# A change to a kernel

A Trainium2 kernel in raw Bass. Each change is traced through the code before it is run; then its result is given, and at the end why.

## The inputs

The reference program's inputs, by name, type and shape:

~~~text
x: float32 [32, 32, 256]
itok_B_0_7: int32 [32]
fside_8xS_0: float32 [8, 32]
L0_cond_weights: float32 [8, 32, 32]
L0_ffn_gate_w: float32 [256, 768]
L0_ffn_up_w: float32 [256, 768]
L0_ffn_down_w: float32 [768, 256]
L0_ffn_gate_scale: float32 [768]
L0_ffn_up_scale: float32 [768]
L0_ffn_down_scale: float32 [256]
~~~

## The kernel

This version passes the check below.

~~~python
from contextlib import ExitStack
import concourse.bass as bass
from concourse import mybir
ALU = mybir.AluOpType
ACT = mybir.ActivationFunctionType
BF16 = mybir.dt.bfloat16
F32 = mybir.dt.float32
F32R = mybir.dt.float32r
I32 = mybir.dt.int32
U32 = mybir.dt.uint32
P = 128
def adaln_ffn(
    nc: bass.Bass,
    x: bass.AP,
    subjects: bass.AP,
    consts: bass.AP,
    weights: bass.AP,
    down_scale: bass.AP,
    out: bass.AP,
):
    B, C, T = out.shape
    D = C
    N = 8
    J = P // C
    G = B // J
    KC = T // P
    IC = weights.shape[0]
    HALVES = 2
    TOK = B * D // HALVES
    GH = G // HALVES
    GU = 2 * KC * P
    WCOL = GU + T
    STEPS = IC * HALVES
    LAG = 2
    SLOTS = 4
    BITS = 3
    PAIRS = N // 2
    LAST = 2
    LO_ROW = 32
    WARM = (8, 2, 1, 1)
    STEP = [(i, n) for i in range(IC - 3) for n in range(HALVES)] + [(i, n) for n in range(HALVES)
                                                                     for i in range(IC - 3, IC)]
    HALF_DONE = [max(s for s, (_, m) in enumerate(STEP) if m == n) for n in range(HALVES)]
    assert TOK == 512 and B * C == G * P and weights.shape[2] == WCOL
    EXPONENT = 0x7F800000
    LEAST = 2.0 ** -6
    BELOW = 1.0 - 2.0 ** -15
    SHIFT = 2.0 ** (23 - 3)
    BIAS = N * D
    SCALES = BIAS + D
    CONSTS = SCALES + 2 * IC
    FLAT = G
    out_rows = out.rearrange("(g j) c t -> (j c) g t", j=J)
    with ExitStack() as ctx:
        def sb(name, shape, dt=F32):
            return ctx.enter_context(nc.sbuf_tensor(name, shape, dt))
        def ps(name, shape):
            return ctx.enter_context(nc.psum_tensor(name, shape, F32))
        def sem(name):
            return ctx.enter_context(nc.semaphore(name))
        x_sb = sb("x_sb", [P, G, T])
        subj_i = sb("subj_i", [P, G + B], I32)
        const_in = sb("const_in", [P, CONSTS])
        cond_rep = const_in[:, 0:BIAS].rearrange("p (q e d) -> p q e d", e=2, d=D)
        bias_in = const_in[:, BIAS:BIAS + D]
        scale_col = const_in[:, SCALES:CONSTS]
        down_sc = sb("down_sc", [P, T])
        w_in = sb("w_in", [P, IC, WCOL])
        w_big = sb("w_big", [P, IC, WCOL])
        w_q = sb("w_q", [P, IC, WCOL], F32R)
        bit_of = sb("bit_of", [P, BITS], I32)
        iota_p = sb("iota_p", [P, 1])
        big_least = sb("big_least", [P, 1])
        warm = sb("warm", [P, P], BF16)
        ones_f = sb("ones_f", [P, P])
        ones_r = sb("ones_r", [P, P], F32R)
        pick_b = sb("pick_b", [P, B])
        cond_bd = sb("cond_bd", [P, G, P])
        bits_sb = sb("bits_sb", [P, BITS - 1, G], I32)
        bias_r = sb("bias_r", [P, D], F32R)
        bias_tok = sb("bias_tok", [P, B, D], F32R)
        h_hi = sb("h_hi", [P, HALVES, KC, TOK], F32R)
        h_lo = sb("h_lo", [P, HALVES, KC, TOK], F32R)
        silu = sb("silu", [P, 2, TOK])
        fuse = sb("fuse", [P, SLOTS, TOK])
        f_hi = sb("f_hi", [P, SLOTS, TOK], F32R)
        f_lo = sb("f_lo", [P, SLOTS, TOK], F32R)
        y_sc = sb("y_sc", [P, G, T])
        res = sb("res", [P, G, T])
        acc = ps("acc", [P, 4, 512])
        gu = ps("gu", [P, 2, 2, 512])
        gu_flat = gu.rearrange("p s w c -> p (s w c)")
        warm_ps = gu[:, 0, 0]
        tree = [gu_flat[:, at:at + 512].rearrange("p (q g d) -> p q g d", g=GH, d=D) for at in (512 + 256, 3 * 512)]
        bits = [acc[:, 3, 0:G].bitcast(I32), bits_sb[:, 0], bits_sb[:, 1]]
        subj_in = sem("subj_in")
        const_ld = sem("const_ld")
        down_sc_ld = sem("down_sc_ld")
        x_ld = [sem(f"x_ld{n}") for n in range(HALVES)]
        w_ld = [sem(f"w_ld{i}") for i in range(IC)]
        warm_set = sem("warm_set")
        iota_made = sem("iota_made")
        ones_set = sem("ones_set")
        least_set = sem("least_set")
        bit_set = sem("bit_set")
        bd_zeroed = sem("bd_zeroed")
        bits_made = sem("bits_made")
        bias_pick_made = sem("bias_pick_made")
        tree_even = [sem(f"tree_even{n}") for n in range(HALVES)]
        tree_level = [sem(f"tree_level{n}") for n in range(HALVES)]
        cond_placed = [sem(f"cond_placed{n}") for n in range(HALVES)]
        bias_hi_made = sem("bias_hi_made")
        bias_lo_made = sem("bias_lo_made")
        bias_placed = sem("bias_placed")
        ones_made = sem("ones_made")
        h_made = sem("h_made")
        h_hi_made = sem("h_hi_made")
        h_lo_made = sem("h_lo_made")
        quant_power = sem("quant_power")
        quant_big = sem("quant_big")
        sum_dve = sem("sum_dve")
        sum_pool = sem("sum_pool")
        quant_dve = sem("quant_dve")
        quant_pool = sem("quant_pool")
        gate_made = sem("gate_made")
        up_made = sem("up_made")
        silu_made = sem("silu_made")
        fuse_made = sem("fuse_made")
        f_hi_made = sem("f_hi_made")
        f_lo_made = sem("f_lo_made")
        down_made = sem("down_made")
        y_made = sem("y_made")
        y_scaled = sem("y_scaled")
        res_dve = sem("res_dve")
        res_pool = sem("res_pool")
        stored = sem("stored")
        block = ctx.enter_context(nc.Block())
        GATE = KC * P
        BIGS = ((0, 0, GU), (1, 0, WCOL), (0, GU, WCOL)) + tuple((i, 0, WCOL) for i in range(2, IC))
        DVE_PIECES = ((0, 0, GATE),) + tuple((i, 0, WCOL) for i in range(2, IC))
        POOL_PIECES = ((0, GATE, GU), (1, 0, GU), (0, GU, WCOL), (1, GU, WCOL))
        def big_count(i, lo):
            return 1 + [b for b, (t, l, h) in enumerate(BIGS) if t == i and l <= lo < h][0]
        def wait_quant(eng, i, lo):
            for pieces, done in ((DVE_PIECES, quant_dve), (POOL_PIECES, quant_pool)):
                for e, (t, l, h) in enumerate(pieces):
                    if t == i and l <= lo < h:
                        eng.wait_ge(done, e + 1)
        @block.sync
        def _(sp):
            def load_x(n):
                sp.dma_start(x_sb[:, n * GH:(n + 1) * GH], x[n]).then_inc(x_ld[n], 16)
            def load_w(i):
                sp.dma_start(w_in[:, i], weights[i]).then_inc(w_ld[i], 16)
            sp.dma_start(const_in[:], consts).then_inc(const_ld, 16)
            load_x(0)
            load_w(0)
            load_x(1)
            for i in range(1, IC):
                load_w(i)
            sp.dma_start(down_sc[:], down_scale.partition_broadcast(P)).then_inc(down_sc_ld, 16)
            for m0, m1, pool_tiles, dve_tiles in ((0, 2, 1, 1), (2, 4, 2, 2), (4, 5, 3, 2), (5, 7, 4, 3), (7, 8, 4, 4)):
                sp.wait_ge(res_pool, pool_tiles)
                sp.wait_ge(res_dve, dve_tiles)
                sp.dma_start(out_rows[:, m0:m1], res[:, m0:m1]).then_inc(stored, 16)
            sp.wait_ge(stored, 16 * 5)
        @block.scalar
        def _(act):
            act.dma_start(subj_i[:], subjects).then_inc(subj_in, 16)
            def big(b):
                i, lo, hi = BIGS[b]
                act.wait_ge(quant_power, 1 + max(i, 0 if b == 0 else 1))
                nc.scalar.activation(w_big[:, i, lo:hi], w_big[:, i, lo:hi], ACT.Relu, bias=big_least[:],
                                     scale=BELOW * SHIFT).then_inc(quant_big, 1)
            nc.scalar.preload_act_table(ACT.Silu)
            act.wait_ge(const_ld, 16)
            nc.scalar.copy(tree[0][:, 2:PAIRS], cond_rep[:, 2:PAIRS, 0].unsqueeze(2).to_broadcast([P, 2, GH, D])
                           ).then_inc(tree_even[0], 1)
            nc.scalar.copy(tree[1], cond_rep[:, :, 0].unsqueeze(2).to_broadcast([P, PAIRS, GH, D])
                           ).then_inc(tree_even[1], 1)
            def place(n):
                groups = slice(n * GH, (n + 1) * GH)
                act.wait_ge(tree_level[n], BITS)
                for j in range(0, 2):
                    rows = slice(j * C, (j + 1) * C)
                    nc.scalar.copy(cond_bd[rows, groups, j * D:(j + 1) * D],
                                   tree[n][rows, 0]).then_inc(cond_placed[n], 1)
            def high_of_h(n, k):
                act.wait_ge(h_made, KC * n + k + 1)
                nc.scalar.copy(h_hi[:, n, k], acc[:, KC * n + k]).then_inc(h_hi_made, 1)
            act.wait_ge(bd_zeroed, 1)
            act.wait_ge(least_set, 1)
            place(0)
            big(0)
            high_of_h(0, 0)
            place(1)
            high_of_h(0, 1)
            big(1)
            high_of_h(1, 0)
            big(2)
            high_of_h(1, 1)
            def silu_of(s):
                act.wait_ge(gate_made, s + 1)
                if s >= 2:
                    act.wait_ge(fuse_made, s - 1)
                i = STEP[s][0]
                nc.scalar.activation(silu[:, s % 2], gu[:, s % 2, 0], ACT.Silu,
                                     scale=scale_col[:, i:i + 1]).then_inc(silu_made, 1)
            def round_of(s, cols, count):
                act.wait_ge(fuse_made, count)
                if s >= SLOTS:
                    act.wait_ge(down_made, s - SLOTS + 1)
                nc.scalar.copy(f_hi[:, s % SLOTS, cols], fuse[:, s % SLOTS, cols]).then_inc(f_hi_made, 1)
            for s in range(STEPS):
                silu_of(s)
                if s < STEPS - 1:
                    round_of(s, slice(0, TOK), s + 1)
                if s < 2:
                    big(s + 3)
                elif s in (3, 4):
                    big(s + 2)
            for q in range(LAST):
                round_of(STEPS - 1, slice(q * TOK // LAST, (q + 1) * TOK // LAST), STEPS + q)
        @block.gpsimd
        def _(pool):
            nc.gpsimd.iota(iota_p[:], [[0, 1]], base=0, channel_multiplier=1,
                           allow_small_or_imprecise_dtypes=True).then_inc(iota_made, 1)
            pool.wait_ge(iota_made, 1)
            nc.gpsimd.iota(iota_p[LO_ROW:2 * LO_ROW], [[0, 1]], base=0, channel_multiplier=1,
                           allow_small_or_imprecise_dtypes=True).then_inc(iota_made, 1)
            pool.wait_ge(iota_made, 2)
            pool.wait_ge(const_ld, 16)
            nc.gpsimd.tensor_copy(bias_r[:], bias_in).then_inc(bias_hi_made, 1)
            pool.wait_ge(bias_hi_made, 1)
            nc.gpsimd.tensor_tensor(bias_r[LO_ROW:2 * LO_ROW], bias_in[LO_ROW:2 * LO_ROW],
                                    bias_r[LO_ROW:2 * LO_ROW].bitcast(F32), ALU.subtract).then_inc(bias_lo_made, 1)
            pool.wait_ge(bias_pick_made, 1)
            pool.wait_ge(bias_lo_made, 1)
            for n in range(HALVES):
                batches = slice(n * TOK // D, (n + 1) * TOK // D)
                shape = [P, TOK // D, D]
                nc.gpsimd.tensor_tensor(bias_tok[:, batches], pick_b[:, batches].unsqueeze(2).to_broadcast(shape),
                                        bias_r[:].bitcast(F32).unsqueeze(1).to_broadcast(shape),
                                        ALU.mult).then_inc(bias_placed, 1)
            for e, (i, lo, hi) in enumerate(POOL_PIECES):
                pool.wait_ge(quant_big, big_count(i, lo))
                nc.gpsimd.tensor_tensor(w_in[:, i, lo:hi], w_in[:, i, lo:hi], w_big[:, i, lo:hi],
                                        ALU.add).then_inc(sum_pool, 1)
                pool.wait_ge(sum_pool, e + 1)
                nc.gpsimd.tensor_tensor(w_q[:, i, lo:hi], w_in[:, i, lo:hi], w_big[:, i, lo:hi],
                                        ALU.subtract).then_inc(quant_pool, 1)
            for m, scaled in ((1, 1), (2, 2), (4, 3), (5, 4)):
                pool.wait_ge(x_ld[m // GH], 16)
                pool.wait_ge(y_scaled, scaled)
                nc.gpsimd.tensor_tensor(res[:, m], y_sc[:, m], x_sb[:, m], ALU.add).then_inc(res_pool, 1)
        @block.vector
        def _(dve):
            def power(i, lo=0, hi=WCOL):
                dve.wait_ge(w_ld[i], 16)
                nc.vector.tensor_scalar(w_big[:, i, lo:hi].bitcast(U32), w_in[:, i, lo:hi].bitcast(U32), EXPONENT,
                                        0, ALU.bitwise_and, ALU.bitwise_or).then_inc(quant_power, 1)
            def add_big(e):
                i, lo, hi = DVE_PIECES[e]
                dve.wait_ge(quant_big, big_count(i, lo))
                nc.vector.tensor_tensor(w_in[:, i, lo:hi], w_in[:, i, lo:hi], w_big[:, i, lo:hi],
                                        ALU.add).then_inc(sum_dve, 1)
            def take_big(e):
                i, lo, hi = DVE_PIECES[e]
                dve.wait_ge(sum_dve, e + 1)
                nc.vector.tensor_tensor(w_q[:, i, lo:hi], w_in[:, i, lo:hi], w_big[:, i, lo:hi],
                                        ALU.subtract).then_inc(quant_dve, 1)
            nc.vector.memset(warm[:].bitcast(U32), 0).then_inc(warm_set, 1)
            nc.vector.memset(ones_f[:], 1.0).then_inc(ones_set, 1)
            nc.vector.memset(big_least[:], LEAST * SHIFT).then_inc(least_set, 1)
            for k in range(BITS):
                nc.vector.memset(bit_of[:, k:k + 1], 1 << k).then_inc(bit_set, 1)
            nc.vector.memset(cond_bd[:], 0.0).then_inc(bd_zeroed, 1)
            dve.wait_ge(ones_set, 1)
            nc.vector.tensor_copy(ones_r[:], ones_f[:]).then_inc(ones_made, 1)
            dve.wait_ge(subj_in, 16)
            dve.wait_ge(bit_set, BITS)
            nc.vector.tensor_tensor(bits[0], subj_i[:, 0:G], bit_of[:, 0:1].to_broadcast([P, G]),
                                    ALU.bitwise_and).then_inc(bits_made, 1)
            nc.vector.tensor_tensor(bits_sb[:], subj_i[:, 0:G].unsqueeze(1).to_broadcast([P, BITS - 1, G]),
                                    bit_of[:, 1:BITS].unsqueeze(2).to_broadcast([P, BITS - 1, G]),
                                    ALU.bitwise_and).then_inc(bits_made, 1)
            dve.wait_ge(iota_made, 2)
            nc.vector.tensor_tensor(pick_b[:], subj_i[:, FLAT:FLAT + B], iota_p[:].to_broadcast([P, B]),
                                    ALU.is_equal).then_inc(bias_pick_made, 1)
            def select(n):
                groups = slice(n * GH, (n + 1) * GH)
                for k in range(BITS):
                    left = PAIRS >> k
                    if k == 0:
                        dve.wait_ge(tree_even[n], 2 - n)
                        to = tree[n]
                        data = cond_rep[:, :, 1].unsqueeze(2).to_broadcast([P, PAIRS, GH, D])
                    else:
                        dve.wait_ge(tree_level[n], k)
                        step = 1 << (k - 1)
                        to = tree[n][:, 0:PAIRS:2 * step]
                        data = tree[n][:, step:PAIRS:2 * step]
                    mask = bits[k][:, groups].unsqueeze(1).unsqueeze(3).to_broadcast([P, left, GH, D])
                    nc.vector.copy_predicated(to, mask, data).then_inc(tree_level[n], 1)
            def place(n):
                groups = slice(n * GH, (n + 1) * GH)
                dve.wait_ge(tree_level[n], BITS)
                for j in range(2, J):
                    rows = slice(j * C, (j + 1) * C)
                    nc.vector.tensor_copy(cond_bd[rows, groups, j * D:(j + 1) * D],
                                          tree[n][rows, 0]).then_inc(cond_placed[n], 1)
            dve.wait_ge(const_ld, 16)
            nc.vector.tensor_copy(tree[0][:, 0:2], cond_rep[:, 0:2, 0].unsqueeze(2).to_broadcast([P, 2, GH, D])
                                  ).then_inc(tree_even[0], 1)
            dve.wait_ge(bits_made, 2)
            select(0)
            dve.wait_ge(bd_zeroed, 1)
            place(0)
            power(0)
            select(1)
            place(1)
            power(1)
            add_big(0)
            take_big(0)
            def rest_of_h(n):
                for k in range(KC):
                    dve.wait_ge(h_hi_made, KC * n + k + 1)
                    nc.vector.tensor_tensor(h_lo[:, n, k], acc[:, KC * n + k], h_hi[:, n, k].bitcast(F32),
                                            ALU.subtract).then_inc(h_lo_made, 1)
            rest_of_h(0)
            rest_of_h(1)
            def fuse_of(s, cols):
                dve.wait_ge(up_made, s + 1)
                dve.wait_ge(silu_made, s + 1)
                if s >= SLOTS:
                    dve.wait_ge(f_lo_made, s - SLOTS + 1)
                i = STEP[s][0]
                nc.vector.scalar_tensor_tensor(
                    fuse[:, s % SLOTS, cols], gu[:, s % 2, 1, cols], scale_col[:, IC + i:IC + i + 1],
                    silu[:, s % 2, cols], ALU.mult, ALU.mult).then_inc(fuse_made, 1)
            def rest_of(s, cols, count):
                dve.wait_ge(f_hi_made, count)
                if s >= SLOTS:
                    dve.wait_ge(down_made, s - SLOTS + 1)
                nc.vector.tensor_tensor(f_lo[:, s % SLOTS, cols], fuse[:, s % SLOTS, cols],
                                        f_hi[:, s % SLOTS, cols].bitcast(F32),
                                        ALU.subtract).then_inc(f_lo_made, 1)
            whole = slice(0, TOK)
            def scale_y(m0, m1):
                col = (m0 % 2) * T
                nc.vector.tensor_tensor(y_sc[:, m0:m1],
                                        acc[:, m0 // 2, col:col + (m1 - m0) * T].rearrange("p (m t) -> p m t", t=T),
                                        down_sc[:].unsqueeze(1).to_broadcast([P, m1 - m0, T]),
                                        ALU.mult).then_inc(y_scaled, 1)
            def add_x(m, count):
                dve.wait_ge(y_scaled, count)
                nc.vector.tensor_tensor(res[:, m], y_sc[:, m], x_sb[:, m], ALU.add).then_inc(res_dve, 1)
            for s in range(STEPS - 1):
                fuse_of(s, whole)
                if s == 0:
                    power(2)
                elif s == 3:
                    power(4)
                elif s in (1, 2):
                    add_big(s)
                elif s in (4, 5):
                    add_big(s - 1)
                rest_of(s, whole, s + 1)
                if s == 0:
                    power(3)
                elif s == 3:
                    power(5)
                elif s in (1, 2):
                    take_big(s)
                elif s in (4, 5):
                    take_big(s - 1)
            dve.wait_ge(down_sc_ld, 16)
            for n in range(HALVES):
                dve.wait_ge(x_ld[n], 16)
            dve.wait_ge(down_made, HALF_DONE[0] + 1)
            scale_y(0, 2)
            scale_y(2, 4)
            add_x(0, 1)
            pieces = [slice(q * TOK // LAST, (q + 1) * TOK // LAST) for q in range(LAST)]
            for q in range(LAST):
                fuse_of(STEPS - 1, pieces[q])
            for q in range(LAST):
                rest_of(STEPS - 1, pieces[q], STEPS + q)
            add_x(3, 2)
            dve.wait_ge(y_made, 2)
            scale_y(4, 5)
            scale_y(5, 6)
            dve.wait_ge(y_made, 4)
            scale_y(6, 8)
            add_x(6, 5)
            add_x(7, 5)
        @block.tensor
        def _(pe):
            def keep_warm(count):
                for _ in range(count):
                    nc.tensor.matmul(warm_ps, warm[:], warm[:].unsqueeze(1).to_broadcast([P, TOK // P, P]), start=True, stop=True)
            pe.wait_ge(warm_set, 1)
            keep_warm(WARM[0])
            for k in range(BITS):
                pe.wait_ge(tree_level[0], k + 1)
                keep_warm(WARM[k + 1])
            for n in range(HALVES):
                pe.wait_ge(cond_placed[n], J)
                pe.wait_ge(x_ld[n], 16)
                for k in range(KC):
                    bank = acc[:, KC * n + k]
                    for g in range(GH):
                        nc.tensor.matmul(bank[:, g * P:(g + 1) * P], x_sb[:, n * GH + g, k * P:(k + 1) * P],
                                         cond_bd[:, n * GH + g], start=(g == 0), stop=False,
                                         skip_group_check=True)
                    if k == 0:
                        pe.wait_ge(ones_made, 1)
                        pe.wait_ge(bias_placed, n + 1)
                    nc.tensor.matmul(bank, ones_r[:], bias_tok[:, n * TOK // D:(n + 1) * TOK // D],
                                     start=False, stop=True, skip_group_check=True).then_inc(h_made, 1)
            GU_ORDER = (((0, 0), (1, 0), (0, 1), (1, 1)), ((0, 0), (0, 1), (1, 0), (1, 1)))
            def gate_up(s):
                i, n = STEP[s]
                if s >= 2:
                    pe.wait_ge(silu_made, s - 1)
                wait_quant(pe, i, 0)
                for v, part in GU_ORDER[s < 2]:
                    h, h_sem = ((h_hi, h_hi_made), (h_lo, h_lo_made))[v]
                    if part == 1 and v == 0 and i == 0:
                        wait_quant(pe, i, GATE)
                    if part == 1 and v == 0 and s >= 2:
                        pe.wait_ge(fuse_made, s - 1)
                    for k in range(KC):
                        if s < 2:
                            pe.wait_ge(h_sem, KC * n + k + 1)
                        col = (part * KC + k) * P
                        last = nc.tensor.matmul(gu[:, s % 2, part], w_q[:, i, col:col + P], h[:, n, k],
                                                start=(v == 0 and k == 0), stop=(v == 1 and k == KC - 1))
                    if v == 1:
                        last.then_inc((gate_made, up_made)[part], 1)
            def down_tile(s, v, m):
                i, n = STEP[s]
                tile = n * GH + m
                return nc.tensor.matmul(acc[:, tile // 2, (tile % 2) * T:(tile % 2 + 1) * T],
                                        (f_hi, f_lo)[v][:, s % SLOTS, m * P:(m + 1) * P], w_q[:, i, GU:WCOL],
                                        start=(i == 0 and v == 0 and tile % 2 == 0),
                                        stop=(i == IC - 1 and v == 1), skip_group_check=True)
            def down(s):
                i, n = STEP[s]
                wait_quant(pe, i, GU)
                pe.wait_ge(f_hi_made, s + 1)
                for m in range(GH):
                    down_tile(s, 0, m)
                pe.wait_ge(f_lo_made, s + 1)
                for m in range(GH):
                    last = down_tile(s, 1, m)
                last.then_inc(down_made, 1)
            for s in range(STEPS):
                gate_up(s)
                if s >= LAG:
                    down(s - LAG)
            down(STEPS - 2)
            for q in range(LAST):
                pe.wait_ge(f_hi_made, STEPS + q)
                for m in range(q * GH // LAST, (q + 1) * GH // LAST):
                    down_tile(STEPS - 1, 0, m)
                pe.wait_ge(f_lo_made, STEPS + q)
                for m in range(q * GH // LAST, (q + 1) * GH // LAST):
                    down_tile(STEPS - 1, 1, m).then_inc(y_made, 1)
def _layouts(inputs):
    import numpy as np
    x = np.asarray(inputs["x"])
    subjects = np.asarray(inputs["itok_B_0_7"]).reshape(-1)
    bias = np.asarray(inputs["fside_8xS_0"])
    cond = np.asarray(inputs["L0_cond_weights"])
    gate, up, down = (np.asarray(inputs[f"L0_ffn_{n}_w"]) for n in ("gate", "up", "down"))
    scales = [np.asarray(inputs[f"L0_ffn_{n}_scale"]) for n in ("gate", "up")]
    b, c, t = x.shape
    n, _, d = cond.shape
    j = P // c
    g = b // j
    kc, ic = t // P, gate.shape[1] // P
    halves = x.reshape(2, g // 2, j, c, t).transpose(0, 2, 3, 1, 4).reshape(2, P, g // 2, t)
    own = np.repeat(subjects.reshape(g, j).T, c, axis=0)
    subj = np.concatenate([own, np.tile(subjects[None], (P, 1))], axis=1)
    cond_rows = np.tile(cond.transpose(1, 0, 2).reshape(c, n * d), (j, 1))
    bias_rows = np.zeros((P, d), bias.dtype)
    bias_rows[0:n] = bias
    bias_rows[32:32 + n] = bias
    scale_cols = np.concatenate([s.reshape(ic, P).T for s in scales], axis=1)
    consts = np.concatenate([cond_rows, bias_rows, scale_cols], axis=1)
    parts = [w.reshape(kc, P, ic, P).transpose(2, 1, 0, 3).reshape(ic, P, kc * P) for w in (gate, up)]
    weights = np.concatenate([*parts, down.reshape(ic, P, t)], axis=2)
    return {"x": halves, "subjects": subj, "consts": consts, "weights": weights,
            "down_scale": np.asarray(inputs["L0_ffn_down_scale"])}
def kernel(**inputs):
    import numpy as _np
    import concourse.bacc as _bacc
    from concourse import mybir as _mybir
    from concourse.bass_utils import run_bass_kernel_spmd as _run
    nc = _bacc.Bacc("TRN2", target_bir_lowering=False, num_devices=1)
    arrays, args = {}, []
    for name, a in _layouts(inputs).items():
        a = _np.ascontiguousarray(a)
        arrays[f"in_{name}_dram"] = a
        args.append(nc.dram_tensor(f"in_{name}_dram", a.shape, _mybir.dt.from_np(a.dtype), kind="ExternalInput").ap())
    shape = _np.asarray(inputs["x"]).shape
    args.append(nc.dram_tensor("out_0_dram", shape, _mybir.dt.float32, kind="ExternalOutput").ap())
    adaln_ffn(nc, *args)
    r = _run(nc, [arrays], core_ids=[0])
    return r.results[0]["out_0_dram"]
~~~

## The check

Each version is built for the chip and then run in the instruction-level simulator with its race detector on. The run must end, and the outputs must be finite and agree with the reference within bounds. A version can fail by a data race, a semaphore race, a deadlock, NaN or inf, wrong values, a read of memory that it has not written, or a refusal by the build. The simulator fills memory that was never written with NaN and refuses most reads of bytes that still belong to an earlier tile.

## Change 1, to the kernel above

~~~diff
--- before.py
+++ after.py
@@ -98,6 +98,7 @@
         down_sc_ld = sem("down_sc_ld")
         x_ld = [sem(f"x_ld{n}") for n in range(HALVES)]
         w_ld = [sem(f"w_ld{i}") for i in range(IC)]
+        w_down_ld = sem("w_down_ld")
         warm_set = sem("warm_set")
         iota_made = sem("iota_made")
         ones_set = sem("ones_set")
@@ -154,22 +155,32 @@
                 sp.dma_start(w_in[:, i], weights[i]).then_inc(w_ld[i], 16)
             sp.dma_start(const_in[:], consts).then_inc(const_ld, 16)
             load_x(0)
-            load_w(0)
+            sp.dma_start(w_in[:, 0, 0:GU], weights[0, :, 0:GU]).then_inc(w_ld[0], 16)
             load_x(1)
-            for i in range(1, IC):
+            load_w(1)
+            sp.dma_start(w_in[:, 0, GU:WCOL], weights[0, :, GU:WCOL]).then_inc(w_down_ld, 16)
+            for i in range(2, IC):
                 load_w(i)
             sp.dma_start(down_sc[:], down_scale.partition_broadcast(P)).then_inc(down_sc_ld, 16)
-            for m0, m1, pool_tiles, dve_tiles in ((0, 2, 1, 1), (2, 4, 2, 2), (4, 5, 3, 2), (5, 7, 4, 3), (7, 8, 4, 4)):
-                sp.wait_ge(res_pool, pool_tiles)
-                sp.wait_ge(res_dve, dve_tiles)
+            def store(m0, m1):
                 sp.dma_start(out_rows[:, m0:m1], res[:, m0:m1]).then_inc(stored, 16)
+            sp.wait_ge(res_pool, 2)
+            store(0, 2)
+            sp.wait_ge(res_pool, 3)
+            sp.wait_ge(res_dve, 1)
+            store(2, 4)
+            sp.wait_ge(res_pool, 4)
+            sp.wait_ge(res_dve, 2)
+            store(4, 6)
+            sp.wait_ge(res_dve, 4)
+            store(7, 8)
             sp.wait_ge(stored, 16 * 5)
         @block.scalar
         def _(act):
             act.dma_start(subj_i[:], subjects).then_inc(subj_in, 16)
             def big(b):
                 i, lo, hi = BIGS[b]
-                act.wait_ge(quant_power, 1 + max(i, 0 if b == 0 else 1))
+                act.wait_ge(quant_power, b + 1)
                 nc.scalar.activation(w_big[:, i, lo:hi], w_big[:, i, lo:hi], ACT.Relu, bias=big_least[:],
                                      scale=BELOW * SHIFT).then_inc(quant_big, 1)
             nc.scalar.preload_act_table(ACT.Silu)
@@ -191,14 +202,14 @@
             act.wait_ge(bd_zeroed, 1)
             act.wait_ge(least_set, 1)
             place(0)
-            big(0)
             high_of_h(0, 0)
             place(1)
             high_of_h(0, 1)
+            big(0)
+            high_of_h(1, 0)
             big(1)
-            high_of_h(1, 0)
+            high_of_h(1, 1)
             big(2)
-            high_of_h(1, 1)
             def silu_of(s):
                 act.wait_ge(gate_made, s + 1)
                 if s >= 2:
@@ -221,6 +232,8 @@
                     big(s + 2)
             for q in range(LAST):
                 round_of(STEPS - 1, slice(q * TOK // LAST, (q + 1) * TOK // LAST), STEPS + q)
+            act.wait_ge(res_dve, 3)
+            act.dma_start(out_rows[:, 6:7], res[:, 6:7]).then_inc(stored, 16)
         @block.gpsimd
         def _(pool):
             nc.gpsimd.iota(iota_p[:], [[0, 1]], base=0, channel_multiplier=1,
@@ -249,14 +262,17 @@
                 pool.wait_ge(sum_pool, e + 1)
                 nc.gpsimd.tensor_tensor(w_q[:, i, lo:hi], w_in[:, i, lo:hi], w_big[:, i, lo:hi],
                                         ALU.subtract).then_inc(quant_pool, 1)
-            for m, scaled in ((1, 1), (2, 2), (4, 3), (5, 4)):
-                pool.wait_ge(x_ld[m // GH], 16)
+            for n in range(HALVES):
+                pool.wait_ge(x_ld[n], 16)
+            for m, scaled, lows in ((0, 1, 0), (1, 1, STEPS - 1), (2, 2, STEPS + LAST - 1), (4, 3, STEPS + LAST - 1)):
                 pool.wait_ge(y_scaled, scaled)
+                if lows:
+                    pool.wait_ge(f_lo_made, lows)
                 nc.gpsimd.tensor_tensor(res[:, m], y_sc[:, m], x_sb[:, m], ALU.add).then_inc(res_pool, 1)
         @block.vector
         def _(dve):
             def power(i, lo=0, hi=WCOL):
-                dve.wait_ge(w_ld[i], 16)
+                dve.wait_ge(w_down_ld if i == 0 and lo == GU else w_ld[i], 16)
                 nc.vector.tensor_scalar(w_big[:, i, lo:hi].bitcast(U32), w_in[:, i, lo:hi].bitcast(U32), EXPONENT,
                                         0, ALU.bitwise_and, ALU.bitwise_or).then_inc(quant_power, 1)
             def add_big(e):
@@ -316,19 +332,21 @@
             select(0)
             dve.wait_ge(bd_zeroed, 1)
             place(0)
-            power(0)
             select(1)
             place(1)
-            power(1)
+            power(0, 0, GU)
+            def rest_of_h(n, k):
+                dve.wait_ge(h_hi_made, KC * n + k + 1)
+                nc.vector.tensor_tensor(h_lo[:, n, k], acc[:, KC * n + k], h_hi[:, n, k].bitcast(F32),
+                                        ALU.subtract).then_inc(h_lo_made, 1)
+            rest_of_h(0, 0)
             add_big(0)
             take_big(0)
-            def rest_of_h(n):
-                for k in range(KC):
-                    dve.wait_ge(h_hi_made, KC * n + k + 1)
-                    nc.vector.tensor_tensor(h_lo[:, n, k], acc[:, KC * n + k], h_hi[:, n, k].bitcast(F32),
-                                            ALU.subtract).then_inc(h_lo_made, 1)
-            rest_of_h(0)
-            rest_of_h(1)
+            rest_of_h(0, 1)
+            power(1)
+            power(0, GU, WCOL)
+            rest_of_h(1, 0)
+            rest_of_h(1, 1)
             def fuse_of(s, cols):
                 dve.wait_ge(up_made, s + 1)
                 dve.wait_ge(silu_made, s + 1)
@@ -365,6 +383,11 @@
                     add_big(s)
                 elif s in (4, 5):
                     add_big(s - 1)
+                elif s == STEPS - 2:
+                    dve.wait_ge(down_sc_ld, 16)
+                    dve.wait_ge(down_made, HALF_DONE[0] + 1)
+                    scale_y(0, 2)
+                    scale_y(2, 4)
                 rest_of(s, whole, s + 1)
                 if s == 0:
                     power(3)
@@ -374,26 +397,21 @@
                     take_big(s)
                 elif s in (4, 5):
                     take_big(s - 1)
-            dve.wait_ge(down_sc_ld, 16)
-            for n in range(HALVES):
-                dve.wait_ge(x_ld[n], 16)
-            dve.wait_ge(down_made, HALF_DONE[0] + 1)
-            scale_y(0, 2)
-            scale_y(2, 4)
-            add_x(0, 1)
             pieces = [slice(q * TOK // LAST, (q + 1) * TOK // LAST) for q in range(LAST)]
             for q in range(LAST):
                 fuse_of(STEPS - 1, pieces[q])
             for q in range(LAST):
                 rest_of(STEPS - 1, pieces[q], STEPS + q)
+            for n in range(HALVES):
+                dve.wait_ge(x_ld[n], 16)
             add_x(3, 2)
             dve.wait_ge(y_made, 2)
-            scale_y(4, 5)
-            scale_y(5, 6)
+            scale_y(4, 6)
             dve.wait_ge(y_made, 4)
             scale_y(6, 8)
-            add_x(6, 5)
-            add_x(7, 5)
+            add_x(5, 3)
+            add_x(6, 4)
+            add_x(7, 4)
         @block.tensor
         def _(pe):
             def keep_warm(count):
@@ -459,14 +477,23 @@
                 gate_up(s)
                 if s >= LAG:
                     down(s - LAG)
-            down(STEPS - 2)
-            for q in range(LAST):
-                pe.wait_ge(f_hi_made, STEPS + q)
-                for m in range(q * GH // LAST, (q + 1) * GH // LAST):
-                    down_tile(STEPS - 1, 0, m)
-                pe.wait_ge(f_lo_made, STEPS + q)
-                for m in range(q * GH // LAST, (q + 1) * GH // LAST):
-                    down_tile(STEPS - 1, 1, m).then_inc(y_made, 1)
+            def down_both(s, m):
+                down_tile(s, 0, m)
+                return down_tile(s, 1, m)
+            def down_last(m):
+                pe.wait_ge(f_lo_made, STEPS + m * LAST // GH)
+                down_both(STEPS - 1, m).then_inc(y_made, 1)
+            wait_quant(pe, STEP[STEPS - 2][0], GU)
+            wait_quant(pe, STEP[STEPS - 1][0], GU)
+            pe.wait_ge(f_lo_made, STEPS - 1)
+            down_both(STEPS - 2, 0)
+            down_both(STEPS - 2, 1)
+            down_both(STEPS - 2, 2)
+            down_last(0)
+            down_last(1)
+            down_both(STEPS - 2, 3)
+            down_last(2)
+            down_last(3)
 def _layouts(inputs):
     import numpy as np
     x = np.asarray(inputs["x"])
~~~

### Trace

1. The diff, hunk by hunk.
 - New semaphore `w_down_ld`.
 - Sync: the load of `w_in[:, 0]` splits at GU, with the tail on `w_down_ld`. Stores are regrouped as (0,2), (2,4), (4,6), (7,8).
 - Scalar: `big(b)` waits `quant_power >= b + 1`. The `big` and `high_of_h` calls are reordered. Tile 6 is stored from the scalar queue on `stored`.
 - Pool: residual tiles are now 0, 1, 2, 4, with added `f_lo_made` waits and both `x_ld` waits first.
 - Vector: `power` picks `w_down_ld` for the tail, and `rest_of_h(n, k)` is interleaved with the quantisation. The first `scale_y` pair moves into trip 10, `scale_y(4, 6)` is merged, and the `add_x` list changes.
 - Tensor: the last two down steps are interleaved per tile. The first of them no longer touches `down_made`.

2. Sizes. Stores cover tiles 0..7, so G=8 and GH=4. `B*C == G*P` = 1024, and TOK=512 agrees. Two T-wide tiles fill a 512-column bank, so T=256, KC=2, GATE=256, GU=512, WCOL=768. `big` runs for b=0..6, so BIGS has 7 entries, IC=6 and STEPS=12. STEP is (0,0),(0,1),(1,0),(1,1),(2,0),(2,1),(3,0),(4,0),(5,0),(3,1),(4,1),(5,1). HALF_DONE is [8, 11].

3. Does `quant_power >= b + 1` name the right piece? Vector order is `power(0, 0, GU)`=1, `power(1)`=2, `power(0, GU, WCOL)`=3, `power(2)`=4, `power(3)`=5, `power(4)`=6, `power(5)`=7. BIGS order is (0,head), (1), (0,tail), 2, 3, 4, 5. Every b matches its count, and one engine makes all the increments.

4. Who guards the tail bytes `w_in[:, 0, GU:WCOL]`? Their first reader is `power(0, GU, WCOL)`, where `i == 0 and lo == GU` selects `w_down_ld`. Pool's piece (0,GU,WCOL) waits `quant_big` 3, which follows big(2), which follows `quant_power` 3. Vector's add on columns 0..255 and Pool's on 256..511 wait `quant_big` 1, which follows the head load. The chain holds for both parts.

5. Can the prologue lock up?
 - Vector does select and place for both halves, then power head (1), then `rest_of_h(0, 0)` on `h_hi_made` 1.
 - Scalar does place(0), then high_of_h(0,0) on `h_made` 1. That needs `cond_placed[0]` at 4, two from each engine, and `bias_placed` 1 from Pool, which depends only on `pick_b` and the constants.
 - Scalar's place(1) needs `tree_level[1]` 3, which Vector has already queued. high_of_h(0,1) follows, then big(0) with `quant_power` 1 already made.
 - Vector's add_big(0), take_big(0), rest_of_h(0,1), power(1) and power tail follow. Scalar's high_of_h(1,0) depends on the tensor engine only, big(1) needs 2, high_of_h(1,1), big(2) needs 3.
 - Both powers precede Vector's rest_of_h(1,0), so no cycle forms.
 `h_hi_made` and `h_lo_made` still rise in order (0,0), (0,1), (1,0), (1,1), as `KC * n + k + 1` assumes.

6. PSUM in the prologue. The scalar read of an acc bank precedes the vector read through `h_hi_made`. While Vector reads bank 0 or 1, the tensor engine may write bank 2 or 3, which are separate banks. Bank 3 holds `bits[0]`; the tensor engine writes it only after `cond_placed[1]` at 4, hence after select(1). down(0) comes after gate_up(1), which waits `h_lo_made` 4, so acc banks are read out before being overwritten. In place(1) Scalar and Vector read gu bank 3 on rows 0..63 and 64..127. The Trainium skill's PSUM page says different quadrants of one bank do not collide.

7. Middle trips. At s=1 add_big(1) waits `quant_big` 4, from big(3) at scalar trip 0, needing `quant_power` 4 from power(2), issued before rest_of(0). At s=2, `quant_big` 5 needs power(3). At s=4 and 5, big(5) and big(6) need counts 6 and 7, both queued in trip 3. All are met.

8. Trip 10: does Vector wait on something that waits on rest_of(10)? It waits `down_made` 9, meaning down(8), run after gate_up(10). gate_up(10) needs `silu_made` 9 and `fuse_made` 9; down(8) needs `f_lo_made` 9. All come from trips 0..8. No cycle. down(8) is STEP (5,0), the last write into banks 0 and 1; steps 9..11 have n=1 and write banks 2 and 3. So the scaling reads finished sums without a collision. `down_sc_ld` is waited just before.

9. Does losing one `down_made` increment starve anyone? The count ends at 10. The largest waits are 9 (scale_y) and 8 (`s - SLOTS + 1` for s=11). Nothing waits for 11 or 12.

10. Last tensor steps. `f_lo_made` reaches 11 after rest_of(10), then 12 and 13 after the two pieces. `down_last` waits 12, 12, 13, 13 for m=0..3, matching columns 0..255 and 256..511. `f_hi_made` is no longer waited here, but each rest_of first waits it at the same count, so reads of `f_hi` are ordered through Vector. `wait_quant` for i=4 and i=5 asks `quant_dve` 4 and 5, made in trips 4 and 5. Every accumulation has `start` false since i is 4 or 5; each output tile gets both steps, both halves of f, once.

11. `y_made` 2 means tiles 4 and 5 have received everything: matmuls complete in program order, as the TensorE page states. scale_y(4,6) then reads bank 2 in full (col 0, 512 columns) while the tensor engine writes only bank 3. `y_made` 4 covers bank 3 before scale_y(6,8).

12. Residuals. `y_scaled` is 1, 2, 3, 4 for (0,2), (2,4), (4,6), (6,8). Pool: tiles 0 and 1 wait 1, tile 2 waits 2, tile 4 waits 3. Vector: tile 3 waits 2, tile 5 waits 3, tiles 6 and 7 wait 4. Each tile is made once. Pool's extra waits, 11 and 13, are reachable, and nothing before `f_lo_made` 13 waits for Pool's residuals. The removed x_ld waits reappear before add_x(3), and Pool has its own.

13. Stores. `res_pool` 2 covers tiles 0, 1; 3 with `res_dve` 1 covers 2, 3; 4 with `res_dve` 2 covers 4, 5; `res_dve` 3 covers 6 and 4 covers 7. All five stores fill `stored` to 80. Could the two queues sharing `stored` make a wait ambiguous? The DMA page warns about intermediate counts with DMAs in flight, but the only wait is the full `16 * 5`, which needs every increment. The slice 6:7 has the same form as the kept 7:8, and the scalar queue may issue plain DMAs.

14. Forecast. No cycle, count error or missing order was found. The riskiest new access is the early read of acc banks 0 and 1 in trip 10, closed by `dve.wait_ge(down_made, HALF_DONE[0] + 1)`; next is `stored` raised from two queues, closed by the wait for all 80. A pass is expected.

Verdict before the run: it passes the check (chance of passing: 88 in 100).

### Result

The version passed the check. It also gave the right result on a Trainium2 chip.

## Why change 1 passed

A near version failed with a data race:

~~~text
PsumBankConflict: PSUM bank conflict (core 0): DVE READ(acc) and the earlier PE WRITE(acc) both use PSUM bank 2, partitions 0-31, and nothing orders them: the earlier instruction is PE instruction #220 and engine DVE is only synchronized with PE instructions through #216.
Prior Instruction I-725 :  PE Matmult out=[dt.float32@acc_set+1280:[[2048, 128], [1, 256]]] in=[dt.float32r@w_q_set+4352:[[4608, 128], [1, 256]], dt.float32r@f_lo_set+1664:[[2048, 128], [1, 128]]] start_tensor_calc=False stop_tensor_calc=True tile_size=(128, 128) tile_position=(0, 0)  update:S[y_made]++1
[cut]
~~~

From that version to this one:

~~~diff
--- before.py
+++ after.py
@@ -167,6 +167,8 @@
             sp.wait_ge(res_pool, 2)
             store(0, 2)
+            sp.wait_ge(res_pool, 3)
+            sp.wait_ge(res_dve, 1)
+            store(2, 4)
             sp.wait_ge(res_pool, 4)
-            store(2, 4)
             sp.wait_ge(res_dve, 2)
             store(4, 6)
@@ -261,6 +263,7 @@
                 nc.gpsimd.tensor_tensor(w_q[:, i, lo:hi], w_in[:, i, lo:hi], w_big[:, i, lo:hi],
                                         ALU.subtract).then_inc(quant_pool, 1)
-            pool.wait_ge(x_ld[0], 16)
-            for m, scaled, lows in ((0, 1, 0), (1, 1, STEPS - 1), (2, 2, STEPS + LAST - 1), (3, 2, STEPS + LAST - 1)):
+            for n in range(HALVES):
+                pool.wait_ge(x_ld[n], 16)
+            for m, scaled, lows in ((0, 1, 0), (1, 1, STEPS - 1), (2, 2, STEPS + LAST - 1), (4, 3, STEPS + LAST - 1)):
                 pool.wait_ge(y_scaled, scaled)
                 if lows:
@@ -400,10 +403,14 @@
             for q in range(LAST):
                 rest_of(STEPS - 1, pieces[q], STEPS + q)
-            for m in range(GH, G):
-                dve.wait_ge(y_made, m - GH + 1)
-                scale_y(m, m + 1)
-            dve.wait_ge(x_ld[1], 16)
-            for m in range(GH, G):
-                add_x(m, m - GH + 3)
+            for n in range(HALVES):
+                dve.wait_ge(x_ld[n], 16)
+            add_x(3, 2)
+            dve.wait_ge(y_made, 2)
+            scale_y(4, 6)
+            dve.wait_ge(y_made, 4)
+            scale_y(6, 8)
+            add_x(5, 3)
+            add_x(6, 4)
+            add_x(7, 4)
         @block.tensor
         def _(pe):
@@ -484,6 +491,6 @@
             down_both(STEPS - 2, 2)
             down_last(0)
+            down_last(1)
             down_both(STEPS - 2, 3)
-            down_last(1)
             down_last(2)
             down_last(3)
~~~

The easiest place to break is the scaling of the second half's sums while the tensor engine is still adding to them. Tiles 4 and 5 share acc bank 2 and tiles 6 and 7 share bank 3, so a finished tile is not a free bank. Here `dve.wait_ge(y_made, 2)` stands before `scale_y(4, 6)`. The order `down_last(0)`, `down_last(1)`, `down_both(STEPS - 2, 3)` leaves only bank 3 writes after that count. `dve.wait_ge(y_made, 4)` guards bank 3 in the same way.

The near version waited `y_made` at `m - GH + 1`, which is 1 for tile 4, and then scaled that tile alone. PE #216 is the first `y_made` increment. Two matmuls of `down_both(STEPS - 2, 3)` and two of `down_last(1)` follow, which makes #220 the second increment. Its output at 1280 is bank 2, columns 256 on: tile 5. The read likely is `scale_y(4, 5)`; the message names only `DVE READ(acc)`.

The rule comes from the PSUM skill page, and the message agrees: two engines on one bank and quadrant collide even at disjoint columns. By the same code, tile 6 at count 3 would meet tile 7's writes in bank 3 (not run).

The trace in hindsight. The forecast was right. Step 11 decided it: `y_made` 2 closes bank 2, and later tensor writes go to bank 3 only. That is the point where the near version failed, though step 14 ranked the early read of banks 0 and 1 as riskier. Recounted: `quant_power` 1 to 7, `down_made` ending at 10 with largest waits 9 and 8, `f_lo_made` 11 to 13, `res_pool` 4, `res_dve` 4, `stored` 80. Step 2 inferred T=256 from two tiles filling a bank; the message's 256-column output at 1280 confirms it. The pass settles the doubts over the prologue's cycle, trip 10 and the two queues raising `stored`; the right result on the chip agrees.

To carry over. When a PSUM evacuation is split or merged by tile, map each tile to its bank and check that the count waited for covers the last matmul into that whole bank, not only into the columns read.
